# A change to a kernel

A Trainium2 kernel in raw Bass. Each change is traced through the code before it is run; then its result is given, and at the end why.

## The inputs

From the reference program:

~~~python
kernel_name = 'mk_decoder_postln_d2_seqx_r4_2741c6'
~~~

The reference program's inputs, by name, type and shape:

~~~text
x: float32 [2, 1024, 256]
ctx_1024: float32 [2, 77, 256]
L0_attn_q_w1: float32 [256, 1024]
L0_attn_q_b1: float32 [1024]
L0_attn_q_w2: float32 [1024, 256]
L0_attn_q_b2: float32 [256]
L0_attn_k_w1: float32 [256, 1024]
L0_attn_k_b1: float32 [1024]
L0_attn_k_w2: float32 [1024, 256]
L0_attn_k_b2: float32 [256]
L0_attn_v_w1: float32 [256, 1024]
L0_attn_v_b1: float32 [1024]
L0_attn_v_w2: float32 [1024, 256]
L0_attn_v_b2: float32 [256]
L0_attn_proj_w: float32 [256, 256]
L0_attn_proj_b: float32 [256]
L0_xattn_Wq: float32 [1024, 256]
L0_xattn_Wk: float32 [256, 256]
L0_xattn_Wv: float32 [256, 256]
L0_xattn_Wo: float32 [256, 1024]
L0_ffn_gate_w: float32 [8, 256]
L0_ffn_w_gate: float32 [8, 256, 352]
L0_ffn_w_up: float32 [8, 256, 352]
L0_ffn_w_down: float32 [8, 352, 256]
L0_ffn_sw_gate: float32 [256, 704]
L0_ffn_sw_up: float32 [256, 704]
L0_ffn_sw_down: float32 [704, 256]
L1_attn_ln_w: float32 [256]
L1_attn_ln_b: float32 [256]
L1_attn_w_slow: float32 [256, 3088]
L1_attn_w_out: float32 [1024, 256]
L1_xattn_w_concat: float32 [256, 256]
L1_ffn_w1_w: float32 [1024, 256]
L1_ffn_w1_s: float32 [1024]
L1_ffn_w2_w: float32 [1024, 256]
L1_ffn_w2_s: float32 [1024]
L1_ffn_h1_w: float32 [1024, 1024]
L1_ffn_h1_s: float32 [1024]
L1_ffn_h2_w: float32 [1024, 1024]
L1_ffn_h2_s: float32 [1024]
L1_ffn_w3_w: float32 [256, 1024]
L1_ffn_w3_s: float32 [256]
~~~

## The kernel

This version passes the check below. Parts that the changes do not touch are left out, as marked.

~~~python
from contextlib import ExitStack
import concourse.bass as bass
from concourse import mybir
F32 = mybir.dt.float32
F32R = mybir.dt.float32r
ALU = mybir.AluOpType
ACT = mybir.ActivationFunctionType
AX = mybir.AxisListType
P = 128
B, N, D = 2, 1024, 256
T = B * N
NT = T // P
# ... lines 13 to 15 left out
GW = T // G
NH = 16
HD = D // NH
HID = 1024
KH = HID // P
S = 77
FL = NH * S
FB = -(-FL // P)
E, F = 8, 352
NE = E + 2
EPS = 1e-5
ds = bass.ds
class Ctx:
    def __init__(self, nc, stack):
        self.nc, self.stack = nc, stack
    def sb(self, name, shape, dt=F32):
        return self.stack.enter_context(self.nc.sbuf_tensor(name, shape, dt))
    def ps(self, name, shape, dt=F32):
        return self.stack.enter_context(self.nc.psum_tensor(name, shape, dt))
    def sems(self, *names):
        return [self.stack.enter_context(self.nc.semaphore(n)) for n in names]
def ring(per_loop, i, j, depth):
    return per_loop * i + max(0, j - depth + 1)
def self_attention_qkv(nc, glob, w, scr):
    with ExitStack() as stack:
# ... lines 41 to 48 left out
        full = c.sb("qkv_full", [P, GW])
# ... lines 50 to 52 left out
        loaded, h_ready, h_done, o_ready, o_done, parts_ready, st0, st1 = c.sems(
            "a_loaded", "a_h_ready", "a_h_done", "a_o_ready", "a_o_done", "a_parts_ready", "a_st0", "a_st1")
        stored = [st0, st1]
        V = glob["V"]
        NLOAD = 16 * 12
        with nc.Block() as block:
            @block.sync
            def _(sp):
# ... lines 61 to 66 left out
                sp.dma_start(b2v[:], w["b2v"].to_broadcast([P, D])).then_inc(loaded, 16)
                sp.dma_start(glob["X"][:], w["x"].rearrange("(t p) d -> p t d", p=P)).then_inc(glob["x_loaded"], 16)
                with sp.Fori(0, B) as b:
                    for half in range(2):
                        for j in range(4):
                            br, mt = j // 2, j % 2
                            sp.wait_ge(parts_ready, 8 * b + 4 * half + j + 1)
                            sp.dma_start(
                                scr["qk"][br, :, ds(b * D + mt * P, P), half * 512:half * 512 + 512]
# ... lines 76 to 80 left out
            def _(pe):
                pe.wait_ge(loaded, NLOAD)
                with pe.Fori(0, G) as t:
                    def up(br):
                        for m in range(KH):
                            j = br * KH + m
                            pe.wait_ge(h_done, ring(3 * KH, t, j, 4))
                            for k in range(KD):
                                mm = pe.matmul(hb[:, j % 4], w1[:, br, k, m * P:m * P + P],
                                               xT[:, k, ds(t * GW, GW)], start=k == 0, stop=k == KD - 1)
                            mm.then_inc(h_ready, 1)
                    def down(br):
                        pe.wait_ge(h_done, 3 * KH * t + (br + 1) * KH)
                        for u in range(2 if br < 2 else GT):
                            j = 2 * br + u
                            pe.wait_ge(o_done, ring(8, t, j, 2))
                            for k in range(KH):
                                if br < 2:
                                    mm = pe.matmul(ob[:, j % 2], w2[:, br, k, u * P:u * P + P],
                                                   hid[:, br, k], start=k == 0, stop=k == KH - 1)
                                else:
                                    mm = pe.matmul(ob[:, j % 2, 0:D], hid[:, br, k, u * P:u * P + P],
                                                   w2[:, br, k], start=k == 0, stop=k == KH - 1)
                            mm.then_inc(o_ready, 1)
# ... lines 105 to 110 left out
            @block.scalar
            def _(act):
                act.wait_ge(loaded, NLOAD)
                with act.Fori(0, G) as t:
                    for j in range(3 * KH):
                        br, m = j // KH, j % KH
                        act.wait_ge(h_ready, 3 * KH * t + j + 1)
                        act.activation(hid[:, br, m], hb[:, j % 4], ACT.Gelu,
                                       bias=b1[:, br, m:m + 1]).then_inc(h_done, 1)
            @block.vector
            def _(dve):
                dve.memset(V[:, :, :, HD:HD + 1], 1.0)
                dve.wait_ge(loaded, NLOAD)
                with dve.Fori(0, G) as t:
                    for j in range(8):
                        if j < 4:
                            br, mt = j // 2, j % 2
                            dve.drain()
                            dve.wait_ge(o_ready, 8 * t + j + 1)
                            dve.tensor_scalar(full[:], ob[:, j % 2], b2[:, br, mt:mt + 1], None,
                                              ALU.add).then_inc(o_done, 1)
                            dve.drain()
                            dve.wait_ge(stored[j % 2], 16 * (2 * t + j // 2))
                            dve.tensor_copy(parts[:, j % 2, 0], full[:])
                            dve.drain()
                            dve.tensor_tensor(parts[:, j % 2, 1], full[:], parts[:, j % 2, 0].bitcast(F32),
                                              ALU.subtract).then_inc(parts_ready, 1)
                        else:
                            dve.wait_ge(o_ready, 8 * t + j + 1)
                            v = V[:, ds(t * GT + j - 4, 1), :, 0:HD].rearrange("p a h d -> p (a h) d")
                            dve.tensor_tensor(v, ob[:, j % 2, 0:D].rearrange("p (h d) -> p h d", h=NH),
                                              b2v[:].rearrange("p (h d) -> p h d", h=NH),
                                              ALU.add).then_inc(o_done, 1)
            @block.gpsimd
            def _(pool):
                pool.memset(glob["ident"][:], 0.0)
                pool.drain()
                pool.affine_select(out=glob["ident"][:], in_=glob["ident"][:], compare_op=ALU.not_equal,
                                   fill=1.0, base=0, pattern=[[-1, P]], channel_multiplier=1)
                pool.memset(glob["mhalf"][:], -0.5)
# ... lines 151 to 165 stand in the diff
        nmp = c.sb("at_nmp", [NQ, 2, P], F32R)
        outT = c.sb("at_outT", [P, 512])
        rc = c.sb("at_rc", [P, 4])
        s1 = c.ps("at_s1", [P, 2, 512])
        s2 = c.ps("at_s2", [P, 2, 512])
# ... lines 171 to 192 stand in the diff
                sp.wait_ge(const_ready, 1)
                def load(n, p):
                    for part in range(2):
                        for k in (part, part + 2):
                            sp.dma_start(qs[k * HD:(k + 1) * HD, p].bitcast(F32),
                                         scr["qk"][0, part, ds(n * HD, HD), :]).then_inc(ld[p], 16)
                        for k in (2 * part, 2 * part + 1):
                            sp.dma_start(ks[k * HD:(k + 1) * HD, p].bitcast(F32),
                                         scr["qk"][1, part, ds(n * HD, HD), :]).then_inc(ld[p], 16)
                    sp.dma_start(qs[4 * HD:KR, p].bitcast(F32), zero[:].bitcast(F32)).then_inc(ld[p], 16)
                def maxima(n, p):
                    sp.wait_ge(nmp_ready, n + 1)
# ... lines 205 to 234 stand in the diff
                def turn_out(n, qh):
                    pe.wait_ge(out_ready, 2 * n + qh + 1)
                    pe.wait_ge(to_done, 2 * n + qh)
                    for st in range(4):
                        t = pe.transpose(to[:, st * P:st * P + P], outT[:, st * P:st * P + P], ident[:])
                    t.then_inc(to_ready, 1)
                def values(n, p, s):
                    qh, kt = s // NQ, s % NQ
                    pe.wait_ge(p_ready, 16 * n + s + 1)
                    if s == 0:
# ... lines 245 to 293 stand in the diff
                    dve.wait_ge(s1_ready, 16 * n + u + 1)
                    dve.reduce_max(mx[:, u // 2, u % 2:u % 2 + 1], s1[:, u % 2], AX.X).then_inc(s1_done, 1)
# ... lines 296 to 305 stand in the diff
                    dve.drain()
                    dve.tensor_tensor(nmp[:, 1], nmT[:], nmp[:, 0].bitcast(F32), ALU.subtract)\
# ... lines 308 to 357 stand in the diff
        pe.wait_ge(s["tb_done"], ring(per, g, k, 2))
        for st in range(GT):
            t = pe.transpose(tb[:, k, st * P:st * P + P], xs[:, st, k * P:k * P + P], ident[:])
        t.then_inc(s["tb_ready"], 1)
def stage_group(pool, s, g, xs, src, per=2):
    pool.wait_ge(s["tb_ready"], per * g)
    pool.tensor_copy(xs[:], src[:, ds(g * GT, GT), :]).then_inc(s["xs_ready"], 1)
def rstd_group(pool, s, n, mv, rstd, glob, k):
    eps, mhalf = glob["eps"], glob["mhalf"]
    pool.wait_ge(s["mv_ready"], n)
    pool.tensor_tensor(rstd[:], mv[:, :, 1], eps[:].to_broadcast([P, k]), ALU.add)
    pool.drain()
    pool.tensor_tensor(rstd[:], rstd[:], mhalf[:].to_broadcast([P, k]), ALU.pow).then_inc(s["rstd_ready"], 1)
def stats(dve, s, r, st6, mv, k):
    dve.drain()
    for i in range(k):
        dve.bn_stats(st6[:, i], r(i))
    dve.drain()
    for i in range(k):
        a = dve.bn_aggr(mv[:, i], st6[:, i])
    a.then_inc(s["mv_ready"], 1)
def attention_out(nc, glob, w):
    with ExitStack() as stack:
        c = Ctx(nc, stack)
        xs = c.sb("c_xs", [P, GT, D])
        xT = c.sb("c_xT", [P, KD, GW])
        pw = c.sb("c_pw", [P, KD, D])
        pb = c.sb("c_pb", [P, D])
        r = c.sb("c_r", [P, GT, D])
        st6 = c.sb("c_st6", [P, GT, 6])
        mv = c.sb("c_mv", [P, GT, 2])
        rstd = c.sb("c_rstd", [P, GT])
        tb = c.ps("c_tb", [P, 2, 512])
        acc = c.ps("c_acc", [P, 4, 512])
        names = ["loaded", "xs_ready", "tb_ready", "tb_done", "acc_ready", "acc_done", "mv_ready", "rstd_ready"]
        s = dict(zip(names, c.sems(*["c_" + n for n in names])))
        X, ident = glob["X"], glob["ident"]
        with nc.Block() as block:
            @block.sync
            def _(sp):
                sp.dma_start(pw[:], w["proj_w"].rearrange("(k p) n -> p k n", p=P)).then_inc(s["loaded"], 16)
                sp.dma_start(pb[:], w["proj_b"].to_broadcast([P, D])).then_inc(s["loaded"], 16)
            @block.gpsimd
            def _(pool):
                with pool.Fori(0, G) as g:
# ... lines 403 to 405 left out
            def _(pe):
                pe.wait_ge(s["loaded"], 32)
                with pe.Fori(0, G) as g:
                    turn_group(pe, s, g, xs, tb, ident)
                    pe.wait_ge(s["tb_done"], 2 * g + 2)
                    for st in range(GT):
                        pe.wait_ge(s["acc_done"], GT * g)
                        for k in range(KD):
                            mm = pe.matmul(acc[:, st, 0:D], xT[:, k, st * P:st * P + P], pw[:, k],
                                           start=k == 0, stop=k == KD - 1)
                        mm.then_inc(s["acc_ready"], 1)
            @block.scalar
            def _(act):
                with act.Fori(0, G) as g:
# ... lines 420 to 423 left out
            def _(dve):
                dve.wait_ge(s["loaded"], 32)
                with dve.Fori(0, G) as g:
                    dve.drain()
                    for st in range(GT):
                        dve.wait_ge(s["acc_ready"], GT * g + st + 1)
                        dve.tensor_tensor(r[:, st], acc[:, st, 0:D], pb[:], ALU.add).then_inc(s["acc_done"], 1)
                    dve.drain()
                    dve.tensor_tensor(r[:], r[:], X[:, ds(g * GT, GT), :], ALU.add)
                    stats(dve, s, lambda i: r[:, i], st6, mv, GT)
                    dve.wait_ge(s["rstd_ready"], g + 1)
                    for st in range(GT):
                        dve.tensor_scalar(X[:, ds(g * GT + st, 1), :].rearrange("p a d -> p (a d)"), r[:, st],
                                          mv[:, st, 0:1], rstd[:, st:st + 1], ALU.subtract, ALU.mult)
def cross_attention(nc, glob, w, scr, first):
    tag = "e" if first else "h"
    scale = 64.0 ** -0.5 if first else float(HD) ** -0.5
    with ExitStack() as stack:
# ... lines 442 to 445 left out
        BS = B * S
        LAST = FL - (FB - 1) * P
        with ExitStack() as inner:
            d = Ctx(nc, inner)
            cT = d.sb(tag + "_cT", [P, KD, BS])
            loaded, kv_ready, kv_done, m_ready, m_done, o_ready, o_done, stored, back, zeroed = d.sems(
                *[tag + "p_" + n for n in ("loaded", "kv_ready", "kv_done", "m_ready", "m_done", "o_ready",
                                           "o_done", "stored", "back", "zeroed")])
            if first:
# ... lines 455 to 459 left out
                vstage = d.sb("e_vstage", [S, B, NH, D])
# ... lines 461 to 465 left out
                with nc.Block() as block:
# ... lines 467 to 482 left out
                    def _(pe):
                        pe.wait_ge(loaded, 80)
                        for kv, wt in enumerate((wk, wv)):
                            for mt in range(KD):
                                for k in range(KD):
                                    mm = pe.matmul(kvb[:, kv, mt * BS:(mt + 1) * BS], wt[:, k, mt * P:mt * P + P],
                                                   cT[:, k], start=k == 0, stop=k == KD - 1)
                            mm.then_inc(kv_ready, 1)
                        pe.wait_ge(kv_done, 2)
                        for rt in range(KH):
                            for half in range(2):
# ... lines 494 to 498 left out
                                for k in range(KD):
                                    mm = pe.matmul(mb[:, half, k * BS:(k + 1) * BS], wq[rows, rt, k * P:k * P + P],
                                                   kvT[rows, 0, tile], start=True, stop=True)
                                mm.then_inc(m_ready, 1)
                                if j >= 4:
                                    pe.wait_ge(o_done, j - 3)
                                for b in range(B):
                                    mm = pe.matmul(vb[0:S, 2 * (rt % 2) + half, b * D:(b + 1) * D],
                                                   kvT[rows, 1, tile, b * S:(b + 1) * S], wo[rows, rt],
                                                   start=True, stop=True)
                                mm.then_inc(o_ready, 1)
# ... lines 510 to 530 left out
            else:
                wc = d.sb("h_wc", [P, KD, D])
                vb = d.ps("h_vb", [P, 2, 512])
                with nc.Block() as block:
                    @block.sync
                    def _(sp):
                        sp.dma_start(wc[:], w["WcT"].rearrange("(k p) n -> p k n", p=P)).then_inc(loaded, 16)
                        sp.wait_ge(zeroed, 1)
                        for h in range(NH):
                            r0 = (h % 8) * HD
                            sp.dma_start(keys[r0:r0 + HD, :, h // 8, h * S:(h + 1) * S],
                                         w["ctxT"][h * HD:(h + 1) * HD].rearrange("r (b s) -> r b s", b=B))\
# ... lines 543 to 552 left out
                    def _(pe):
                        pe.wait_ge(loaded, 16 * (NH + 1))
                        for j in range(B * FB):
# ... lines 556 to 559 left out
                            for k in range(KD):
                                mm = pe.matmul(vb[0:rows, j % 2, 0:D], keys[:, b, k, blk * P:blk * P + rows],
                                               wc[:, k], start=k == 0, stop=k == KD - 1)
                            mm.then_inc(o_ready, 1)
# ... lines 564 to 568 left out
        mx = c.sb(tag + "_mx", [P, 2, NH])
        sm = c.sb(tag + "_sm", [P, 2, NH])
# ... lines 571 to 576 left out
        names = ["xs_ready", "tb_ready", "tb_done", "s_ready", "d_ready", "e_ready", "p_ready",
                 "acc_ready", "acc_done", "mv_ready", "rstd_ready"]
        s = dict(zip(names, c.sems(*[tag + "_" + n for n in names])))
# ... lines 580 to 586 left out
        with nc.Block() as block:
            @block.gpsimd
            def _(pool):
                with pool.Fori(0, G) as g:
# ... lines 591 to 593 left out
            def _(pe):
                with pe.Fori(0, G) as g:
                    b = g // 2
                    def scores(st):
                        pe.wait_ge(s["d_ready"], GT * g + st)
                        for group in products:
                            for i, (a, z, k) in enumerate(group):
                                mm = pe.matmul(sc[:, a:z], xT[:, k, st * P:st * P + P],
                                               keys[:, ds(b, 1), k, a:z].rearrange("p a n -> p (a n)"),
                                               start=i == 0, stop=i == len(group) - 1)
                        mm.then_inc(s["s_ready"], 1)
# ... lines 605 to 607 left out
                    for st in range(GT):
                        if st < GT - 1:
                            scores(st + 1)
                        pe.wait_ge(s["p_ready"], GT * g + st + 1)
                        for q in range(NB3):
                            j = KD + NB3 * st + q
                            pe.wait_ge(s["tb_done"], ring(PER, g, j, 2))
# ... lines 615 to 620 left out
                        pe.wait_ge(s["acc_done"], ring(GT, g, st, 2))
                        for blk in range(FB):
                            rows = P if blk < FB - 1 else LAST
                            mm = pe.matmul(acc[:, st % 2, 0:D], pT[0:rows, blk],
                                           vals[0:rows, ds(b, 1), blk].rearrange("p a n -> p (a n)"),
                                           start=blk == 0, stop=blk == FB - 1)
                        mm.then_inc(s["acc_ready"], 1)
            @block.scalar
            def _(act):
                with act.Fori(0, G) as g:
# ... lines 631 to 633 left out
                    def exps(st):
                        act.wait_ge(s["d_ready"], GT * g + st + 1)
                        act.activation(pr[:, st % 2], pr[:, st % 2], ACT.Exp, scale=scale)\
                           .then_inc(s["e_ready"], 1)
                    exps(0)
                    for st in range(GT):
                        if st < GT - 1:
                            exps(st + 1)
                        for q in range(NB3):
# ... lines 643 to 647 left out
                            else:
                                full = (FB - 1) % 4
                                act.copy(pT[:, 4 * q:FB - 1], tb[:, j % 2, 0:full * P]
                                         .rearrange("p (a n) -> p a n", n=P))
                                act.copy(pT[0:LAST, FB - 1], tb[0:LAST, j % 2, full * P:full * P + P])\
                                   .then_inc(s["tb_done"], 1)
            @block.vector
            def _(dve):
                with dve.Fori(0, G) as g:
                    def shift(st):
# ... lines 658 to 662 left out
                        dve.tensor_tensor(pr[:, q].rearrange("p (h s) -> p h s", s=S),
                                          sc[:, 0:FL].rearrange("p (h s) -> p h s", s=S),
                                          mx[:, q].rearrange("p (h a) -> p h a", a=1).to_broadcast([P, NH, S]),
                                          ALU.subtract).then_inc(s["d_ready"], 1)
                    def norm(st):
# ... lines 668 to 670 left out
                        dve.tensor_reduce(sm[:, q], e, AX.X, ALU.add)
                        dve.drain()
                        dve.reciprocal(sm[:, q], sm[:, q])
                        dve.drain()
                        dve.tensor_tensor(e, e, sm[:, q].rearrange("p (h a) -> p h a", a=1)
                                          .to_broadcast([P, NH, S]), ALU.mult).then_inc(s["p_ready"], 1)
                    def residual(st):
                        dve.wait_ge(s["acc_ready"], GT * g + st + 1)
                        dve.tensor_tensor(r[:, st], acc[:, st % 2, 0:D],
                                          X[:, ds(g * GT + st, 1), :].rearrange("p a d -> p (a d)"),
                                          ALU.add).then_inc(s["acc_done"], 1)
# ... lines 682 to 691 left out
                    for st in range(GT):
                        dve.tensor_scalar(X[:, ds(g * GT + st, 1), :].rearrange("p a d -> p (a d)"), r[:, st],
                                          mv[:, st, 0:1], rstd[:, st:st + 1], ALU.subtract, ALU.mult)
def mixture_of_experts(nc, glob, w):
    FT = -(-F // P)
    FP = [min(P, F - P * i) for i in range(FT)]
    with ExitStack() as stack:
        c = Ctx(nc, stack)
        xs = c.sb("f_xs", [P, GT, D])
        XT = c.sb("f_XT", [P, KD, T])
# ... lines 702 to 728 left out
        s = dict(zip(names, c.sems(*["f_" + n for n in names])))
# ... lines 730 to 732 left out
        with nc.Block() as block:
            @block.sync
            def _(sp):
                def load(e, p):
                    sp.dma_start(wgu[:, p], w["w_gu"][ds(e, 1)].rearrange("a u (k p) f -> p (a u) k f", p=P))\
                      .then_inc(wl[p], 16)
                    sp.dma_start(wd[:, p, 0:FT - 1], w["w_dn"][ds(e, 1), 0:(FT - 1) * P]
                                 .rearrange("a (k p) d -> p (a k) d", p=P)).then_inc(wl[p], 16)
                    sp.dma_start(wd[0:FP[-1], p, FT - 1], w["w_dn"][ds(e, 1), (FT - 1) * P:F]
                                 .rearrange("a p d -> p (a d)")).then_inc(wl[p], 16)
# ... lines 743 to 750 left out
            def _(pool):
# ... lines 752 to 758 left out
                with pool.Fori(0, NE // 2) as i:
                    for p in range(2):
                        e = 2 * i + p
                        pool.wait_ge(s["acc_done"], NT * e)
                        pool.tensor_copy(ce[:, p:p + 1], comb[:, ds(e, 1)]).then_inc(s["ce_ready"], 1)
# ... lines 764 to 766 left out
            def _(pe):
                pe.wait_ge(s["loaded"], 16)
                with pe.Fori(0, G) as g:
# ... lines 770 to 772 left out
                    for k in range(KD):
                        mm = pe.matmul(acc[0:E, 0], gw[:, k], XT[:, k, ds(g * GW, GW)], start=k == 0,
                                       stop=k == KD - 1)
                    mm.then_inc(s["l_ready"], 1)
# ... lines 777 to 780 left out
                with pe.Fori(0, NE // 2) as i:
                    for p in range(2):
                        e = 2 * i + p
                        def up(g):
                            for hm in range(FT):
                                j = FT * g + hm
                                pe.wait_ge(s["h_done"], ring(HPE, e, j, 2))
                                if j == 0:
                                    pe.wait_ge(wl[p], 48 * (i + 1))
                                for u in range(2):
                                    for k in range(KD):
                                        mm = pe.matmul(gu[0:FP[hm], j % 2, u],
# ... lines 793 to 795 left out
                                mm.then_inc(s["gu_ready"], 1)
                        def down(g):
                            pe.wait_ge(s["h_done"], HPE * e + FT * (g + 1))
                            for st in range(GT):
                                pe.wait_ge(s["acc_done"], ring(NT, e, GT * g + st, 2))
                                for hm in range(FT):
                                    mm = pe.matmul(acc[:, st % 2, 0:D], hid[0:FP[hm], g % 2, hm, st * P:st * P + P],
                                                   wd[0:FP[hm], p, hm], start=hm == 0, stop=hm == FT - 1)
                                mm.then_inc(s["acc_ready"], 1)
# ... lines 805 to 810 left out
            def _(act):
                with act.Fori(0, G) as g:
                    for k in range(KD):
                        act.wait_ge(s["tb_ready"], KD * g + k + 1)
                        act.copy(XT[:, k, ds(g * GW, GW)], tb[:, k]).then_inc(s["tb_done"], 1)
                    act.wait_ge(s["sub_ready"], 2 * g + 2)
                    act.activation(pe_[:], lg[:], ACT.Exp).then_inc(s["exp_ready"], 1)
                with act.Fori(0, NE) as e:
                    for j in range(HPE):
                        act.wait_ge(s["gu_ready"], HPE * e + j + 1)
                        act.wait_ge(s["h_done"], ring(HPE, e, j, 2))
# ... lines 822 to 824 left out
            def _(dve):
# ... lines 826 to 839 left out
                with dve.Fori(0, G) as g:
# ... lines 841 to 849 left out
                    dve.tensor_tensor(lg[:], tmp[:], wide(m0), ALU.subtract).then_inc(s["sub_ready"], 1)
# ... lines 851 to 880 left out
                    dve.tensor_tensor(comb[:, 0:E, ds(g * GT, GT)].rearrange("p e s -> p s e"), hot1[:], hot2[:],
                                      ALU.add).then_inc(s["x_ready"], 1)
                with dve.Fori(0, NE // 2) as i:
                    for p in range(2):
                        e = 2 * i + p
                        def hidden(g):
                            for hm in range(FT):
# ... lines 888 to 890 left out
                                dve.tensor_tensor(hid[0:n, g % 2, hm], sg[0:n, j % 2], gu[0:n, j % 2, 1],
                                                  ALU.mult).then_inc(s["h_done"], 1)
                        def add_up(g):
                            if g == 0:
                                dve.wait_ge(s["ce_ready"], e + 1)
                            for st in range(GT):
                                t = g * GT + st
                                dve.wait_ge(s["acc_ready"], NT * e + t + 1)
                                dve.scalar_tensor_tensor(out=X[:, t], in0=acc[:, st % 2, 0:D],
                                                         scalar=ce[:, p, t:t + 1], in1=X[:, t], op0=ALU.mult,
                                                         op1=ALU.add).then_inc(s["acc_done"], 1)
# ... lines 902 to 912 left out
def delta_rule(nc, glob, w):
# ... lines 914 to 916 left out
    with ExitStack() as stack:
# ... lines 918 to 946 left out
        s = dict(zip(names, c.sems(*["g_" + n for n in names])))
# ... lines 948 to 950 left out
        with nc.Block() as block:
            @block.sync
            def _(sp):
# ... lines 954 to 956 left out
                sp.dma_start(lnw[:], w["ln_w"].to_broadcast([P, D])).then_inc(s["loaded"], 16)
                sp.dma_start(lnb[:], w["ln_b"].to_broadcast([P, D])).then_inc(s["loaded"], 16)
            @block.gpsimd
            def _(pool):
                def dot_products(p):
                    pool.wait_ge(s["qk_ready"], p + 1)
                    q0, k0, q1, k1 = qk[:, 0, 0], qk[:, 0, 1], qk[:, 1, 0], qk[:, 1, 1]
                    for i, (a, b) in enumerate(((k0, q0), (k0, k1), (k0, q1), (k1, q1))):
                        pool.tensor_tensor(prod[:, i], a, b, ALU.mult).then_inc(s["prod_ready"], 1)
# ... lines 966 to 979 left out
            def _(pe):
                def project(p):
# ... lines 982 to 989 left out
                    for j in range(2 * CH):
# ... lines 991 to 999 left out
                        for k in range(KD):
                            mm = pe.matmul(ch[:, j % 3, 0:width], hT[:, tm, k], ws[:, k, q * 512:q * 512 + width],
                                           start=k == 0, stop=k == KD - 1)
                        mm.then_inc(s["ch_ready"], 1)
                def project_out(p):
# ... lines 1005 to 1012 left out
                    for tm in range(2):
                        pe.wait_ge(s["tb_done"], 4 * p + 2 * tm + 2)
                        pe.wait_ge(s["acc_done"], 2 * p)
                        for k in range(KH):
                            mm = pe.matmul(acc[:, tm, 0:D], oT[:, tm, k], wo[:, k], start=k == 0, stop=k == KH - 1)
# ... lines 1018 to 1133 left out
def gated_mlp(nc, glob, w, y):
    with ExitStack() as stack:
# ... lines 1136 to 1157 left out
        with nc.Block() as block:
# ... lines 1159 to 1178 left out
            def _(pe):
                pe.wait_ge(s["loaded"], NL)
                with pe.Fori(0, G) as g:
                    turn_group(pe, s, g, xs, tb, ident)
                    pe.wait_ge(s["tb_done"], 2 * g + 2)
                    for m in range(KH):
                        pe.wait_ge(s["ab_done"], ring(KH, g, m, 2))
                        for i in range(2):
                            for k in range(KD):
                                mm = pe.matmul(hb[:, 2 * (m % 2) + i], wab[:, i, k, m * P:m * P + P], xT[:, k],
                                               start=k == 0, stop=k == KD - 1)
                        mm.then_inc(s["ab_ready"], 1)
                    for layer in range(2):
# ... lines 1192 to 1195 left out
                        for m in range(KH):
                            pe.wait_ge(s["h_done"], ring(2 * KH, g, KH * layer + m, 4))
                            for k in range(KH):
                                mm = pe.matmul(hb[:, m % 4], wh[:, layer, k, m * P:m * P + P], h[:, layer, k],
# ... lines 1200 to 1202 left out
                    for st in range(GT):
                        pe.wait_ge(s["acc_done"], ring(GT, g, st, 2))
                        for k in range(KH):
                            mm = pe.matmul(acc[:, st % 2, 0:D], h[:, 0, k, st * P:st * P + P], w3[:, k],
# ... lines 1207 to 1209 left out
            def _(act):
                act.wait_ge(s["loaded"], NL)
                with act.Fori(0, G) as g:
# ... lines 1213 to 1220 left out
                    for layer in range(2):
                        for m in range(KH):
                            act.wait_ge(s["h_ready"], 2 * KH * g + KH * layer + m + 1)
                            act.activation(h[:, 1 - layer, m], hb[:, m % 4], ACT.Gelu,
                                           scale=sc[:, 2 + layer, m:m + 1]).then_inc(s["h_done"], 1)
# ... lines 1226 to 1256 left out
            glob["V"] = ca.sb("V", [P, NT, NH, HD + 1])
# ... lines 1258 to 1321 left out
~~~

## The check

Each version is built for the chip and then run in the instruction-level simulator with its race detector on. The run must end, and the outputs must be finite and agree with the reference within bounds. A version can fail by a data race, a semaphore race, a deadlock, NaN or inf, wrong values, a read of memory that it has not written, or a refusal by the build. The simulator fills memory that was never written with NaN and refuses most reads of bytes that still belong to an earlier tile. The race detector takes semaphore waits and drains, with what follows from them, as order. Queue order serves between TensorE's matmuls and transposes, except in the row-tile case below; on another engine it does not order a compute instruction's write after an earlier compute instruction's read, whatever the distance. It also counts as data races, when nothing orders them, two engines on one PSUM bank and 32-partition quadrant, reads included; two matmuls from different row tiles of one tiling mode into one bank and quadrant; and two Pool instructions in which different Q7 cores both read or both write the same 16 partitions, the cores being counted from each operand's start partition. A wait on an engine's compute instruction covers its earlier compute instructions. Most reads of SBUF or PSUM bytes last written under another tensor's name are refused, padding included.

## Change 1, to the kernel above

~~~diff
--- before.py
+++ after.py
@@ -151,15 +151,24 @@
                 pool.memset(glob["eps"][:], EPS)
 def self_attention_heads(nc, glob, scr):
     NQ = N // P
+    VR = 66
+    SB = 4
+    LAG = 3
     KR = 4 * HD + 2
     NLD = 16 * 9
     with ExitStack() as stack:
         c = Ctx(nc, stack)
-        qs = c.sb("at_qs", [KR, 2, N], F32R)
-        ks = c.sb("at_ks", [KR, 2, N], F32R)
+        qs = c.sb("at_qs", [KR, SB, N], F32R)
+        ks = c.sb("at_ks", [KR, SB, N], F32R)
         zero = c.sb("at_zero", [2, N], F32R)
-        vs = c.sb("at_vs", [P, 2, NQ, HD + 1])
-        probs = c.sb("at_probs", [P, 2, NQ, 512])
+        vs = c.sb("at_vs", [P, 2, NQ - 1, VR], F32R)
+        vs7 = c.sb("at_vs7", [P, 2, VR])
+        pfull = c.sb("at_pfull", [P, NQ - 1, 512])
+        pfull7 = c.sb("at_pfull7", [P, 2, 512])
+        phi = c.sb("at_phi", [P, 2, NQ - 1, 512], F32R)
+        plo = c.sb("at_plo", [P, 2, NQ - 1, 512], F32R)
+        olo = c.sb("at_olo", [P, 4, HD + 1])
+        osum = c.sb("at_osum", [P, 4, HD + 1])
         mx = c.sb("at_mx", [P, NQ, 2])
         nm = c.sb("at_nm", [P, NQ])
         nmT = c.sb("at_nmT", [NQ, P])
@@ -171,22 +180,26 @@
         pv = c.ps("at_pv", [P, 2, 512])
         tm = c.ps("at_tm", [P, 512])
         to = c.ps("at_to", [P, 512])
-        (ld0, ld1, mrow0, mrow1, s1_ready, s1_done, s2_ready, p_ready, v_ready, pv_ready, out_ready, to_ready,
-         to_done, nm_ready, tm_ready, nmp_ready, const_ready) = c.sems(
-            "b_ld0", "b_ld1", "b_mrow0", "b_mrow1", "b_s1_ready", "b_s1_done", "b_s2_ready", "b_p_ready",
+        ld = c.sems(*[f"b_ld{i}" for i in range(SB)])
+        mrow = c.sems(*[f"b_mrow{i}" for i in range(SB)])
+        (s1_ready, s1_done, s2_ready, p_ready, v_ready, pv_ready, out_ready, to_ready,
+         to_done, nm_ready, tm_ready, nmp_ready, const_ready, lo_pool, lo_dve) = c.sems(
+            "b_s1_ready", "b_s1_done", "b_s2_ready", "b_p_ready",
             "b_v_ready", "b_pv_ready", "b_out_ready", "b_to_ready", "b_to_done", "b_nm_ready", "b_tm_ready",
-            "b_nmp_ready", "b_const_ready")
-        ld, mrow = [ld0, ld1], [mrow0, mrow1]
+            "b_nmp_ready", "b_const_ready", "b_lo_pool", "b_lo_dve")
         V, ATT, ident = glob["V"], glob["ATT"], glob["ident"]
         NB = B * NH
         def heads(eng, one):
-            one(0, 0, True, False)
-            one(1, 1, True, True)
-            with eng.Fori(1, NB // 2 - 1) as i:
-                one(2 * i, 0, True, True)
-                one(2 * i + 1, 1, True, True)
-            one(NB - 2, 0, True, True)
-            one(NB - 1, 1, False, True)
+            for n in range(SB - 1):
+                one(n, n)
+            with eng.Fori(0, NB // SB - 1) as i:
+                for k in range(SB):
+                    one(SB * i + SB - 1 + k, (SB - 1 + k) % SB)
+            one(NB - 1, SB - 1)
+        def last(n):
+            return isinstance(n, int) and n == NB - 1
+        def of_head(n, q):
+            return n // SB if isinstance(n, int) else (n - q) // SB
         with nc.Block() as block:
             @block.sync
             def _(sp):
@@ -205,30 +218,41 @@
                     for part in range(2):
                         sp.dma_start(qs[4 * HD + part:4 * HD + part + 1, p].bitcast(F32)
                                      .rearrange("a (q r) -> a q r", r=P), nmp[:, part, :].bitcast(F32)).then_inc(mrow[p], 16)
-                load(0, 0)
-                load(1, 1)
+                for n in range(SB):
+                    load(n, n)
                 maxima(0, 0)
-                with sp.Fori(0, NB // 2 - 1) as i:
-                    for p in range(2):
-                        n = 2 * i + p
-                        maxima(n + 1, 1 - p)
+                with sp.Fori(0, NB // SB - 1) as i:
+                    for q in range(SB):
+                        n = SB * i + q
+                        maxima(n + 1, (q + 1) % SB)
                         sp.wait_ge(s2_ready, 16 * (n + 1))
-                        load(n + 2, p)
-                maxima(NB - 1, 1)
+                        load(n + SB, q)
+                for n in range(NB - SB, NB - 1):
+                    maxima(n + 1, (n + 1) % SB)
             @block.tensor
             def _(pe):
                 pe.wait_ge(const_ready, 1)
-                def score_rows(n, p, u):
+                def score_rows(n, q, u):
                     qt, kh = u // 2, u % 2
                     if u == 0:
-                        pe.wait_ge(ld[p], NLD * (n // 2 + 1))
+                        pe.wait_ge(ld[q], NLD * (of_head(n, q) + 1))
                     if isinstance(n, int) and n == 0:
                         if u >= 2:
                             pe.wait_ge(s1_done, u - 1)
                     else:
                         pe.wait_ge(s1_done, 16 * n + u - 1)
-                    pe.matmul(s1[:, u % 2], qs[:, p, qt * P:qt * P + P], ks[:, p, kh * 512:kh * 512 + 512],
+                    pe.matmul(s1[:, u % 2], qs[:, q, qt * P:qt * P + P], ks[:, q, kh * 512:kh * 512 + 512],
                               start=True, stop=True).then_inc(s1_ready, 1)
+                def score_cols(n, q, s):
+                    qh, kt = s // NQ, s % NQ
+                    if s == 0:
+                        pe.wait_ge(mrow[q], 32 * (of_head(n, q) + 1))
+                    if not (isinstance(n, int) and n == 0):
+                        pe.wait_ge(p_ready, 16 * n + s - 1)
+                    elif s >= 2:
+                        pe.wait_ge(p_ready, s - 1)
+                    pe.matmul(s2[:, s % 2], ks[:, q, kt * P:kt * P + P], qs[:, q, qh * 512:qh * 512 + 512],
+                              start=True, stop=True).then_inc(s2_ready, 1)
                 def turn_maxima(n):
                     pe.wait_ge(nm_ready, n + 1)
                     pe.transpose(tm[0:NQ, 0:P], nm[:], ident[:]).then_inc(tm_ready, 1)
@@ -245,49 +269,64 @@
                         pe.wait_ge(v_ready, n + 1)
                     if kt == 0:
                         pe.wait_ge(out_ready, 2 * n)
-                    mm = pe.matmul(pv[0:HD + 1, qh], vs[:, p, kt], probs[:, qh, kt], start=kt == 0,
-                                   stop=kt == NQ - 1)
                     if kt == NQ - 1:
-                        mm.then_inc(pv_ready, 1)
-                def one(n, p, nxt, prev):
-                    for s in range(16):
-                        qh, kt = s // NQ, s % NQ
-                        if s == 0:
-                            pe.wait_ge(mrow[p], 32 * (n // 2 + 1))
-                        pe.wait_ge(p_ready, ring(16, n, s, 2))
-                        pe.matmul(s2[:, s % 2], ks[:, p, kt * P:kt * P + P], qs[:, p, qh * 512:qh * 512 + 512],
-                                  start=True, stop=True).then_inc(s2_ready, 1)
-                        if nxt and 4 <= s < 12:
-                            score_rows(n + 1, 1 - p, 2 * (s - 4))
-                            score_rows(n + 1, 1 - p, 2 * (s - 4) + 1)
-                        if s >= 2:
-                            values(n, p, s - 2)
-                        if s == 3 and prev:
+                        pe.matmul(pv[0:VR, qh], vs7[:, p], pfull7[:, qh], start=False, stop=True)\
+                          .then_inc(pv_ready, 1)
+                    else:
+                        pe.matmul(pv[0:VR, qh], vs[:, p, kt], phi[:, qh, kt], start=kt == 0, stop=False)
+                        if kt == 0:
+                            pe.wait_ge(lo_dve, 2 * n + qh + 1)
+                        else:
+                            pe.wait_ge(lo_pool, 6 + 12 * n + 6 * qh + kt)
+                        pe.matmul(pv[0:VR, qh], vs[:, p, kt], plo[:, qh, kt], start=False, stop=False)
+                def one(n, q):
+                    nq = (q + 1) % SB
+                    for s in range(LAG, 16 + LAG):
+                        if s < 16:
+                            score_cols(n, q, s)
+                        elif not last(n):
+                            score_cols(n + 1, nq, s - 16)
+                        if s < 12 and not last(n):
+                            for u in range(16 * (s - 3) // 9, 16 * (s - 2) // 9):
+                                score_rows(n + 1, nq, u)
+                        values(n, q % 2, s - LAG)
+                        if s == 5 and not (isinstance(n, int) and n == 0):
                             turn_out(n - 1, 1)
-                        if s == 12:
+                        if s == 13 and not last(n):
+                            turn_maxima(n + 1)
+                        if s == 14:
                             turn_out(n, 0)
-                        if s == 13 and nxt:
-                            turn_maxima(n + 1)
-                    values(n, p, 14)
-                    values(n, p, 15)
                 for u in range(16):
                     score_rows(0, 0, u)
                 turn_maxima(0)
+                for u in range(LAG):
+                    score_cols(0, 0, u)
                 heads(pe, one)
                 turn_out(NB - 1, 1)
             @block.scalar
             def _(act):
+                act.preload_act_table(ACT.Exp)
                 with act.Fori(0, NB) as n:
-                    act.wait_ge(pv_ready, 2 * n)
                     for s in range(16):
+                        qh, kt = s // NQ, s % NQ
+                        full = pfull7[:, qh] if kt == NQ - 1 else pfull[:, kt]
+                        if kt == 0:
+                            act.wait_ge(pv_ready, 2 * n + qh)
+                            act.wait_ge(lo_dve, 2 * n + qh)
+                        elif kt < NQ - 1:
+                            act.wait_ge(lo_pool, 12 * n + 6 * qh + kt)
                         act.wait_ge(s2_ready, 16 * n + s + 1)
-                        act.activation(probs[:, s // NQ, s % NQ], s2[:, s % 2], ACT.Exp,
-                                       scale=float(HD) ** -0.5).then_inc(p_ready, 1)
+                        a = act.activation(full, s2[:, s % 2], ACT.Exp, scale=float(HD) ** -0.5)
+                        if kt < NQ - 1:
+                            a = act.activation(phi[:, qh, kt], s2[:, s % 2], ACT.Exp, scale=float(HD) ** -0.5)
+                        a.then_inc(p_ready, 1)
             @block.vector
             def _(dve):
                 dve.memset(zero[:].bitcast(mybir.dt.uint32), 0)
                 dve.memset(ks[4 * HD:KR].bitcast(F32), 1.0)
                 dve.memset(outT[:], 0.0)
+                dve.memset(vs[:].bitcast(F32), 0.0)
+                dve.memset(vs7[:], 0.0)
                 dve.drain()
                 dve.memset(rc[:], 0.0).then_inc(const_ready, 1)
                 def row_max(n, u):
@@ -296,10 +335,11 @@
                 def head_max(n):
                     dve.drain()
                     dve.tensor_reduce(nm[:], mx[:], AX.X, ALU.max, negate=True).then_inc(nm_ready, 1)
-                def split_max(n, p):
+                def split_max(n, q):
                     dve.drain()
                     dve.wait_ge(tm_ready, n + 1)
-                    dve.wait_ge(mrow[1 - p], 32 * ((n + p) // 2))
+                    if q or not isinstance(n, int):
+                        dve.wait_ge(mrow[(q - 1) % SB], 32 * (of_head(n, q) + (1 if q else 0)))
                     dve.tensor_copy(nmT[:], tm[0:NQ, 0:P])
                     dve.drain()
                     dve.tensor_copy(nmp[:, 0], nmT[:])
@@ -308,50 +348,72 @@
                        .then_inc(nmp_ready, 1)
                 def copy_out(n, qh):
                     dve.drain()
-                    dve.wait_ge(pv_ready, 2 * n + qh + 1)
-                    dve.tensor_copy(outT[0:HD + 1], pv[0:HD + 1, qh]).then_inc(out_ready, 1)
+                    dve.wait_ge(pv_ready, 2 * n + qh + 2)
+                    dve.tensor_copy(outT[0:VR], pv[0:VR, qh]).then_inc(out_ready, 1)
                 def normalise(n, qh):
                     dve.wait_ge(to_ready, 2 * n + qh + 1)
                     o = to[:].rearrange("p (s d) -> p s d", d=P)
-                    dve.reciprocal(rc[:].rearrange("p (s d) -> p s d", d=1), o[:, :, HD:HD + 1])
+                    dve.tensor_copy(olo[:], o[:, :, 32:32 + HD + 1])
+                    dve.drain()
+                    dve.tensor_tensor(osum[:], o[:, :, 0:HD + 1], olo[:], ALU.add).then_inc(to_done, 1)
+                    dve.drain()
+                    dve.reciprocal(rc[:].rearrange("p (s d) -> p s d", d=1), osum[:, :, HD:HD + 1])
                     dve.drain()
                     dve.tensor_tensor(ATT[:, ds((n // NH) * NQ + qh * 4, 4), ds((n % NH) * HD, HD)],
-                                      o[:, :, 0:HD], rc[:].rearrange("p (s d) -> p s d", d=1)
-                                      .to_broadcast([P, 4, HD]), ALU.mult).then_inc(to_done, 1)
-                def one(n, p, nxt, prev):
-                    if prev:
+                                      osum[:, :, 0:HD], rc[:].rearrange("p (s d) -> p s d", d=1)
+                                      .to_broadcast([P, 4, HD]), ALU.mult)
+                def low_part(n, qh):
+                    dve.wait_ge(p_ready, 16 * n + NQ * qh + 1)
+                    dve.tensor_tensor(plo[:, qh, 0], pfull[:, 0], phi[:, qh, 0].bitcast(F32), ALU.subtract)\
+                       .then_inc(lo_dve, 1)
+                def take_v(n, p):
+                    dve.drain()
+                    if not (isinstance(n, int) and n < 2):
+                        dve.wait_ge(pv_ready, 2 * n - 1)
+                    v = V[:, ds((n // NH) * NQ, NQ), ds(n % NH, 1), :].rearrange("p k a d -> p k (a d)")
+                    dve.tensor_copy(vs[:, p, :, 0:HD + 1], v[:, 0:NQ - 1])
+                    dve.tensor_copy(vs7[:, p, 0:HD + 1], v[:, NQ - 1])
+                    dve.drain()
+                    dve.tensor_tensor(vs[:, p, :, 32:32 + HD + 1], v[:, 0:NQ - 1],
+                                      vs[:, p, :, 0:HD + 1].bitcast(F32), ALU.subtract).then_inc(v_ready, 1)
+                def one(n, q):
+                    low_part(n, 0)
+                    if not (isinstance(n, int) and n == 0):
                         copy_out(n - 1, 1)
                         normalise(n - 1, 1)
-                    if nxt:
-                        for u in range(12):
-                            row_max(n + 1, u)
-                    copy_out(n, 0)
-                    if nxt:
-                        for u in range(12, 16):
-                            row_max(n + 1, u)
-                        head_max(n + 1)
+                    if last(n):
+                        low_part(n, 1)
+                        copy_out(n, 0)
+                        normalise(n, 0)
+                        return
+                    take_v(n + 1, (q + 1) % 2)
+                    for u in range(16):
+                        if u == 10:
+                            low_part(n, 1)
+                        if u == 14:
+                            copy_out(n, 0)
+                        row_max(n + 1, u)
+                    head_max(n + 1)
+                    split_max(n + 1, (q + 1) % SB)
                     normalise(n, 0)
-                    if nxt:
-                        split_max(n + 1, 1 - p)
                 for u in range(16):
                     row_max(0, u)
                 head_max(0)
+                take_v(0, 0)
                 split_max(0, 0)
                 heads(dve, one)
                 copy_out(NB - 1, 1)
                 normalise(NB - 1, 1)
             @block.gpsimd
             def _(pool):
-                def take(n, p):
-                    pool.tensor_copy(vs[:, p].rearrange("p k d -> p k d"),
-                                     V[:, ds((n // NH) * NQ, NQ), ds(n % NH, 1), :]
-                                     .rearrange("p k a d -> p k (a d)")).then_inc(v_ready, 1)
-                take(0, 0)
-                take(1, 1)
-                with pool.Fori(1, NB // 2) as i:
-                    for p in range(2):
-                        pool.wait_ge(pv_ready, 4 * i + 2 * p - 2)
-                        take(2 * i + p, p)
+                pool.sem_inc(lo_pool, 6)
+                pool.sem_inc(pv_ready, 1)
+                with pool.Fori(0, NB) as n:
+                    for qh in range(2):
+                        for kt in range(1, NQ - 1):
+                            pool.wait_ge(p_ready, 16 * n + NQ * qh + kt + 1)
+                            pool.tensor_tensor(plo[:, qh, kt], pfull[:, kt], phi[:, qh, kt].bitcast(F32),
+                                               ALU.subtract).then_inc(lo_pool, 1)
 def turn_group(pe, s, g, xs, tb, ident, used=0, per=2):
     pe.wait_ge(s["xs_ready"], g + 1)
     for k in range(KD):
~~~

### Trace

1. Hunks in order.
- Constants and tiles: `qs`/`ks` go from 2 to `SB = 4` slots. `vs` gets 66 columns as F32R, and `vs7`, `pfull`, `pfull7`, `phi`, `plo`, `olo`, `osum` are new.
- Semaphores: `ld` and `mrow` become four each, and `lo_pool`, `lo_dve` are new. `heads` becomes 3 static heads, a loop of 4 per trip, and head 31.
- SP: four loads up front, then `load(n + SB, q)`.
- PE: new `score_cols`; `values` lags by 3 and multiplies high and low parts into `pv`; `turn_out(n - 1, 1)` moves to s = 5.
- ACT: two activations per chunk for kt < 7.
- DVE: `low_part`, `take_v`, a new order in `one`, and a split sum in `normalise`.
- Pool: `sem_inc` on `lo_pool` and `pv_ready`, then the `plo` subtractions.

2. Space. Per partition, old qs, ks, vs, probs are about 49 KiB. New qs and ks take 32, phi and plo 56, pfull 14, pfull7 4, vs about 3.6, and the rest about 1, so about 111 KiB. The remaining globals partly lie in left-out lines; V, X and ATT at about 16 KiB each leave the sum well below the roughly 208 KiB usable per the Trainium skill's SBUF page. No space fault shows.

3. Heads and slots. `heads` gives n = 0, 1, 2, then trips 0..6 give 3..30 with q = 3, 0, 1, 2, then 31 with q = 3. `of_head(n, q)` for n = 4i + q gives i. SP's loop i = 0..6 loads heads 4..31 after `s2_ready` reaches 16(n + 1), which follows all score reads of head n. The slots agree.

4. Can two increments meet one `pv_ready` wait? Pool does `pool.sem_inc(pv_ready, 1)` before any subtraction. PE's first `pv_ready` increment, at s = 7 of head 0, comes after waits on `lo_pool` 6 + kt up to 12, which need Pool's later subtractions. Pool's increment therefore always comes first. ACT's wait at n = 0, qh = 1 is for 1 and is met by Pool's increment. Closed by `pe.wait_ge(lo_pool, 6 + 12 * n + 6 * qh + kt)`.

5. ACT reuse. `pfull[:, kt]` is rewritten after `lo_pool` reaches 12n + 6qh + kt; with the offset of 6 that is exactly Pool's subtraction of the preceding half. For kt = 0, `lo_dve` 2n + qh covers the same for DVE. `phi[:, qh]` and `pfull7[:, qh]` are protected by `pv_ready` 2n + qh, which means 2n + qh − 1 finished PE halves, up to (n − 1, qh). These close.

6. s2 and s1 reuse. `score_cols` waits for `p_ready` 16n + s − 1, which is the completion of chunk s − 2, the earlier user of the bank. `score_rows(n, q, u)` waits for `s1_done` 16n + u − 1, the completion of row_max u − 2. The banks are protected; the price is a dependence of PE on how far DVE has come with row maxima.

7. Head 0 on PE and DVE. The prologue runs 16 `score_rows` against 16 `row_max(0, u)`, so `s1_done` is 16. `turn_maxima(0)` meets `head_max(0)`, and `split_max(0, 0)` releases `maxima(0, 0)`. Then `one(0, 0)`: DVE does `low_part(0, 0)`, skips the n − 1 part, does `take_v(1, 1)`, and runs `row_max(1, 0..15)`. PE spreads u over s = 3..11: 0; 1, 2; 3, 4; and so on. At u = 10 DVE needs `p_ready` 9, from chunk 8; `score_cols(0, 0, 8)` is issued at s = 8, where u reaches 9, so progress holds. At u = 14 DVE needs `pv_ready` 2, which is `values` of chunk 7 at s = 10 on PE; u = 12, 13 are issued at that s before it (16·7//9 = 12 to 16·8//9 = 14), and u = 14, 15 at s = 11 need `s1_done` 29 and 30, i.e. row_max(1, 12) and (1, 13), before DVE's copy_out. Head 0 runs through: turn_maxima(1) at s = 13, turn_out(0, 0) at s = 14, then three score_cols of head 1. `s1_done` stands at 32 and `to_ready` at 1.

8. Head 1 on DVE: `low_part(1, 0)` needs `p_ready` 17, available after `score_cols(1, 1, 0)`. Next `copy_out(0, 1)` waits for `pv_ready` 3, i.e. two PE halves plus Pool's 1, and is met. Next `normalise(0, 1)`: `dve.wait_ge(to_ready, 2 * n + qh + 1)` gives `to_ready` ≥ 2. Only after it come `take_v(2, 0)` and `row_max(2, 0)`.

9. Head 1 on PE, s = 3: `score_cols(1, 1, 3)`; the range is 0 to 16//9 = 1, so u = 0, which waits for `s1_done` 16·2 − 1 = 31, met. `values(1, 1, 0)` needs `v_ready` 2, `out_ready` 2 and `lo_dve` 3. `lo_dve` counts (0, 0), (0, 1), (1, 0), so 3 is reached, and `out_ready` 2 follows copy_out(0, 1). s = 3 passes.

10. s = 4: `score_cols(1, 1, 4)`, then `range(16 * (s - 3) // 9, 16 * (s - 2) // 9)` is range(1, 3), u = 1, 2. u = 1 waits for `s1_done` 32, met. u = 2 waits for 32 + 2 − 1 = 33. The 33rd increment is `row_max(2, 0)`, which sits after `normalise(0, 1)` on DVE. Who supplies `to_ready` = 2?

11. `to_ready` rises only in `turn_out`: (0, 0) gave 1, and (0, 1) gives 2. In `one(1, 1)` that call is guarded by `if s == 5 and not (isinstance(n, int) and n == 0): turn_out(n - 1, 1)`, at the end of the s = 5 body. PE is still at s = 4, blocked on 33. No other call to `turn_out(0, 1)` exists; the one after `heads` is for NB − 1.

12. Can PE get past the blocked wait? The PE reorder described in the Trainium skill's TensorE page only pulls LDWEIGHTS forward; matmuls stay in program order and `turn_out` is behind `pe.wait_ge(s1_done, ...)` on the same stream. DVE is a strict FIFO per the same page, so `row_max(2, 0)` cannot overtake `normalise(0, 1)`. The cycle is closed: PE waits for row_max(2, 0), DVE waits for turn_out(0, 1). In the removed code the call was at s = 3, and rows began at s = 4, so the order there did not form it.

13. Remaining places. `take_v(2, 0)` waits for `pv_ready` 3, both halves of head 0, which protects `vs`. `outT` is rewritten by copy_out(n, 0) after normalise(n − 1, 1) has seen `to_ready`. Padding columns of `vs` and `vs7` are cleared by memsets followed by `dve.drain()`. The low-half read `o[:, :, 32:32 + HD + 1]` covers columns 32 to 48, inside the 66 rows of `pv` copied to `outT`. No earlier race shows in head 0.

14. Forecast. The build has no printed reason to refuse, and head 0 traces clean. In head 1 the wait cycle of steps 8 to 12 is fixed by program order and holds on every schedule, so the run should stop with PE and DVE waiting on each other.

Verdict before the run: it deadlocks (chance of passing: 3 in 100).

### Result

The version deadlocked.

~~~text
DeadlockException: Deadlock detected!
simulate(): machine quiescent with 25 timeline(s) still parked — deadlock:
  core 0 I-1013: parked on SemWait { wait: SyncWait { sync_type: semaphore, id: 118, ant_name: Some("b_s1_done"), wait_mode: sem_ge_imm, wait_value: Some(33), wait_reg: None }, receive_overhead_ns: 29 }
  core 0 I-2360: parked on SemWait { wait: SyncWait { sync_type: semaphore, id: 119, ant_name: Some("b_s2_ready"), wait_mode: sem_ge_reg, wait_value: None, wait_reg: Some("Activation_tmp_2357") }, receive_overhead_ns: 8 }
[cut]
~~~

## Trying a fix

Steps 10 to 12 found it. I-1013 on `b_s1_done` with value 33 is step 10's `u = 2` wait at s = 4. The Activation wait on `b_s2_ready`, whose value is unprinted, starves behind PE. The remaining parked timelines are cut.

~~~diff
--- before.py
+++ after.py
@@ -291,5 +291,5 @@
                                 score_rows(n + 1, nq, u)
                         values(n, q % 2, s - LAG)
-                        if s == 5 and not (isinstance(n, int) and n == 0):
+                        if s == 3 and not (isinstance(n, int) and n == 0):
                             turn_out(n - 1, 1)
                         if s == 13 and not last(n):
~~~

At s = 3 only u = 0 is issued, so its wait of 16n + 15 needs no row maximum of head n + 1. `turn_out(n - 1, 1)` then needs `out_ready` 2n and `to_done` 2n - 1, both supplied before `normalise(n - 1, 1)`. The later waits at u = 10 and 14 also recount clean. No space is added; the remaining risk is a race or precision fault that the deadlock hid. Chance of passing: 85 in 100.

The patched version passed the check.

The run confirms the one-line cure on the simulator; the patched version was not run on a chip. The patch removes the cycle and adds no semaphore or wait. It gives up the later slot, s = 5, that the change chose for `turn_out(n - 1, 1)`, and keeps the rest. No other printed call has to move: `turn_out(n, 0)` at s = 14 follows the last score row.

## Why change 1 failed

The rule is the code's program order: an increment cannot be supplied from behind a wait that depends on it. Before the change, `turn_out(n - 1, 1)` stood ahead of the first next-head score row. By the Trainium skill's TensorE page only LDWEIGHTS is pulled ahead and DVE is strict FIFO, so a chip would hang on the failing version too; not run.

The trace in hindsight. The forecast was right. Steps 10 to 12 decided it and hold: step 10 computed the wait that the message prints, step 11 found the single source of the other increment, and step 12 closed the cycle. DVE's own wait on `b_to_ready` is not among the printed lines; the code gives it, and the passing patch, which moves only `turn_out(n - 1, 1)`, bears it out. The `s = 7` of step 4 is right only as the argument inside `values`; in the loop of `one` that call stands at s = 10, as step 7 has it, and the conclusion of step 4 does not change. Step 2's total leaned on left-out globals; the run got past the build, which settles the space doubt. The deadlock by itself did not confirm the reuse claims of steps 5, 6 and 13 for later heads. The patched version passed with the lines of those claims unchanged, apart from the earlier `turn_out(n - 1, 1)`, which supports them under the simulator's schedule.

To carry over. When the order of a software pipeline is changed on any engine, list each wait of a steady head, and of the first and last, against the increment it needs. Follow that increment back through the streams of all engines involved, and check that it does not depend on an instruction queued behind the same wait.
